# A change to a kernel

A Trainium2 kernel in raw Bass. Each change is traced through the code before it is run; then its result is given, and at the end why.

## The kernel

This version passes the check below. Parts that the changes do not touch are left out, as marked.

~~~python
from contextlib import ExitStack
import concourse.bass as bass
from concourse import mybir
P = 128
ALU = mybir.AluOpType
ACT = mybir.ActivationFunctionType
AX = mybir.AxisListType
F32 = mybir.dt.float32
BF16 = mybir.dt.bfloat16
I32 = mybir.dt.int32
U32 = mybir.dt.uint32
class Steps:
# ... lines 13 to 35 left out
def staggered(eng, count, depth, stages, turn=2):
    def edge(steps):
        for i in steps:
# ... lines 39 to 47 left out
def row_sums(nc, lanes, parts):
    tt = nc.vector.tensor_tensor
    each = list(enumerate(parts))
# ... lines 51 to 67 left out
def square_sums(nc, lanes, parts):
    tt = nc.vector.tensor_tensor
    each = [(l, acc, sq.rearrange("p t (w i) -> p t w i", w=8), out) for l, (acc, sq, out) in enumerate(parts)]
# ... lines 71 to 123 left out
def norm_and_project(nc, x_dram, xn_dram, mask_dram, kbias_dram, w, shared, load_ahead, qs_dram, ks_dram, vs_dram, ffn_dram, B, T, C, HEADS,
# ... lines 125 to 129 left out
    TT = 4
    CH = TT * P
    NT = B * T // P
    HT = NT // B
    N = B * T // CH
    NB = N // B
    D = C // HEADS
    E = w["Wr"].shape[1]
    SLOTS = 2
    NQ = vs_dram.shape[0] // B
    HQ = HEADS // NQ
# ... lines 141 to 151 left out
    SUM, NM, VAR, ROOT, REC, NSH, NSL, ZS, MASK = range(9)
# ... lines 153 to 199 left out
    with nc.Block() as block:
        @block.sync
        def _(sp):
# ... lines 203 to 219 left out
            def store(c):
# ... lines 221 to 235 left out
                for q in range(NQ):
                    sp.dma_start(vs_dram[b * NQ + q][:, u * TT:(u + 1) * TT],
# ... lines 238 to 255 left out
            sp.wait_ge(va_out, 16 * NQ * N)
# ... lines 257 to 261 left out
        def _(pool):
# ... lines 263 to 279 left out
            for c in range(N):
                for t0 in AFTER_VALUES.get(c, ()):
                    low(t0)
                last_part(c)
                for t0 in AFTER_OUTPUT.get(c, ()):
# ... lines 285 to 359 left out
        def _(act):
# ... lines 361 to 396 left out
            def take_values(c):
                if c == 0:
                    act.wait_ge(va_set, 1)
                wait(act, va_out, c * (16 * NQ))
# ... lines 401 to 413 left out
            for c in range(N):
                take(c)
                for t0 in AFTER_VALUES.get(c, ()):
# ... lines 417 to 423 left out
                for t0 in AFTER_OUTPUT.get(c, ()):
                    quotient(t0)
        @block.vector
        def _(dve):
# ... lines 428 to 503 left out
                        b2h[:, b:b + 1, :].to_broadcast([P, 2, C]), ALU.mult, ALU.add).then_inc(fo_ok, 1)
            means(0)
            means(1)
            squares(0)
            variances(0)
            roots(0)
            quotient(0)
            quotient(2)
            quotient(4)
            dve.wait_ge(w_in, 16 * 9)
            ts(bqs[:], bq[:], 0.25, None, ALU.mult).then_inc(consts_ok, 1)
            choose(0)
            quotient(6)
            for c in range(N):
                if c == NB:
                    choose(1)
                split(c)
                biased(c)
                for t0 in AFTER_VALUES.get(c, ()):
                    quotient(t0)
                if c == 0:
                    squares(1)
                elif c == 1:
                    variances(1)
                elif c == 2:
                    roots(1)
                elif c == N - 2:
                    zero_sums(0)
                elif c == N - 1:
                    zero_sums(1)
                    ts(st[:, MASK, :], st[:, ZS, :], 0.0, None, ALU.not_equal).then_inc(mask_ok, 1)
                output(c)
                for t0 in AFTER_OUTPUT.get(c, ()):
                    quotient(t0)
            dve.wait_ge(turned, 1)
            ts(kb[:], pg[0:NT, 0:P], -1.0, 2.0 ** 32, ALU.add, ALU.mult).then_inc(kb_ok, 1)
def attention(nc, qs_dram, ks_dram, vs_dram, kbias_dram, mask_dram, att_dram, slots_dram, x_dram, xn_dram, ffn_dram, gamma, x1_dram,
              ahead_a, ahead_r, B, T, C, HEADS, HV, ctx):
    sb = lambda name, shape, dt=F32: ctx.enter_context(nc.sbuf_tensor(name, shape, dt))
    ps = lambda name, shape, dt=F32: ctx.enter_context(nc.psum_tensor(name, shape, dt))
    sem = lambda name: nc.alloc_semaphore(name=name)
    D = C // HEADS
    HQ = 4
    NQ = B * HEADS // HQ
    QB = 512
    NB = T // QB
    KT = T // P
    RT, RC = P // 2, P // 2 - 3 * D
    NEG = -2.0 ** 32
    BF16_ONES = 0x3F803F80
    W1 = 512
    NS = 3
    first = []
    for qt in range(KT):
        for hh in range(0, HQ, 2):
            for i, k0 in enumerate(range(0, (qt + 1) * P, W1)):
                first.append((hh, qt, k0, min(W1, (qt + 1) * P - k0), i))
    groups = []
    for qb in range(NB):
        d = 4 * qb
        for kt in range(d):
            groups.append((qb, [(kt, 0, 512, 0)]))
        groups.append((qb, [(d, 0, 512, 0)]))
        groups.append((qb, [(d + 1, 128, 384, 0), (d + 3, 384, 128, 384)]))
        groups.append((qb, [(d + 2, 256, 256, 0)]))
    NG, N1 = len(groups), len(first)
    ends = [i for i, f in enumerate(first) if f[2] + f[3] == (f[1] + 1) * P]
    last = [max(g for g in range(NG) if groups[g][0] == qb) for qb in range(NB)]
    LAG, NP = 2, 3
    assert NG % NP == 0
    cost1 = [f[3] + 64 for f in first]
    width = [sum(p[2] for p in g[1]) + 64 for g in groups]
    done_at = [max(i for i, f in enumerate(first) if f[1] // 4 == qb) for qb in range(NB)]
    def lead(s):
        return min(0.52, 0.21 + 0.6 * s)
    def plan():
        steps, done, spent, passed, chain_, waiting = [], 0, 0.0, 0.0, [], []
        def chain_step():
            if chain_:
                k, m, qb = chain_.pop(0)
# ... lines 584 to 592 stand in the diff
                done += 1
                chain_step()
                chain_step()
# ... lines 596 to 606 stand in the diff
                if done == NQ * N1:
                    chain_step()
                if n < NQ:
# ... lines 610 to 615 stand in the diff
                    steps.append(("take", vn, last.index(vg), 0))
            if j >= LAG + 1:
                tn, tg = divmod(j - LAG - 1, NG)
                if tg in last:
                    steps.append(("turn", tn, last.index(tg), 0))
        assert done == NQ * N1 and not waiting and not chain_
        return steps
    steps = plan()
    uses = [(kind, n * {"first": N1, "rows": NB, "turn": NB}[kind] + a + 1)
            for kind, n, a, hh in steps if kind in ("first", "rows", "turn")]
    qa = sb("c_qa", [P, 2, HQ, T], BF16)
    ka = sb("c_ka", [P, 2, HQ, T], BF16)
    vh = sb("c_vh", [P, 2, KT, HQ, HV])
    prob = sb("c_prob", [P, NP, HQ, QB])
    osb = sb("c_osb", [P, QB])
    idf = sb("c_idf", [P, P])
    idb = sb("c_idb", [P, P], BF16)
    negk = sb("c_negk", [P, P], BF16)
    cut = sb("c_cut", [P, W1])
    spare = sb("c_spare", [P, 2, W1])
    mx = sb("c_mx", [P, HQ, KT, T // W1])
    nm = sb("c_nm", [P, HQ, KT])
    nr = sb("c_nr", [P, HQ, KT])
    msp = sb("c_msp", [P, HQ, 3, 4], BF16)
    mT = sb("c_mT", [12 * HQ, P], BF16)
    maskq = sb("c_maskq", [P, NQ, KT])
    rec = sb("c_rec", [P, 4, HQ])
    att = sb("c_att", [P, 2, KT, HQ * D])
    G = sb("c_gamma", [P, C])
    TT, NCH, NQB = 4, KT // 4, NQ // B
    part = sb("c_part", [P, NQB, TT, C // NQB])
    ff = sb("c_ff", [P, TT, C])
    stats = sb("c_stats", [P, KT, 6])
    mean, diff, var, root, one, scale = (sb(f"c_{n}", [P, KT]) for n in ("mean", "diff", "var", "root", "one", "scale"))
    g_in, part_in, ahead_in, sum_ok = sem("c_g_in"), sem("c_part_in"), sem("c_ahead_in"), sem("c_sum_ok")
    ahead_chain, x1_ok, x1_out = sem("c_ahead_chain"), sem("c_x1_ok"), sem("c_x1_out")
    A_, R_ = (a.rearrange("p c t e -> p (c t) e") for a in (ahead_a, ahead_r))
    pf = ps("c_pf", [P, 2, 2, W1])
    pst = ps("c_pst", [P, NS, QB])
    po = ps("c_po", [P, QB])
    main_in = [[sem(f"c_main_in{i}_{h}") for h in range(HQ)] for i in range(2)]
    rest_in = [sem(f"c_rest_in{i}") for i in range(2)]
    v_in = [sem(f"c_v_in{i}") for i in range(2)]
    mask_in = sem("c_mask_in")
    const_p = sem("c_const_p")
    main_ok, rest_ok = ([sem(f"c_{n}_ok{i}") for i in range(2)] for n in ("main", "rest"))
    ones_ok, mx_ok = sem("c_ones_ok"), sem("c_mx_ok")
    score_ok = sem("c_score_ok")
    exp_ok = sem("c_exp_ok")
    values_ok = sem("c_values_ok")
    first_ok = sem("c_first_ok")
    max_ok = sem("c_max_ok")
    split_ok = sem("c_split_ok")
    mturn_ok = sem("c_mturn_ok")
    mtake_ok = sem("c_mtake_ok")
    rows_in = sem("c_rows_in")
    take_ok = sem("c_take_ok")
    turn_ok = sem("c_turn_ok")
    att_ok = sem("c_att_ok")
    chain = sem("c_chain")
    chain2 = sem("c_chain2")
    att_out = [sem(f"c_att_out{i}") for i in range(2)]
    spare_ok = sem("c_spare_ok")
    NZ, XW = 24, slots_dram.shape[1]
    NSLOT = slots_dram.shape[0] // P
    TOP_K = 4
    zero = sb("c_zero", [P, NZ, XW])
    zero_ok, filled = sem("c_zero_ok"), sem("c_filled")
    main_at = [RT * (hh % 2) for hh in range(HQ)]
    rest_at = [RT - r for r in main_at]
    EVEN, ODD = slice(0, HQ, 2), slice(1, HQ, 2)
    words = lambda a, r0, s, heads: a[r0:r0 + RC, s, heads, :].bitcast(U32)
    with nc.Block() as block:
        @block.sync
        def _(sp):
            def load(m, s):
                of = lambda a, f, hh: a[f][(m * HQ + hh) * 3 * D:(m * HQ + hh + 1) * 3 * D]
                for hh in range(HQ):
                    r = slice(main_at[hh] + RC, main_at[hh] + RT)
                    sp.dma_start(qa[r, s, hh, :], of(qs_dram, 0, hh)).then_inc(main_in[s][hh], 16)
# ... lines 696 to 715 left out
            for n in range(NQ):
                b = n * HQ // HEADS
                sp.dma_start(maskq[:, n], mask_dram[:, b * KT:(b + 1) * KT]).then_inc(mask_in, 16)
            for kind, n, a, hh in steps:
                if kind == "rows":
# ... lines 721 to 723 left out
                elif kind == "values" and a == NG - 1 and n + 2 < NQ:
                    sp.wait_ge(values_ok, (n + 1) * NG)
                    load(n + 2, n % 2)
            for c in range(NCH):
                sp.wait_ge(x1_ok, c + 1)
                sp.dma_start(x1_dram.rearrange("(n p) c -> p n c", p=P)[:, c * TT:(c + 1) * TT, :], ahead_r[:, c]).then_inc(x1_out, 16)
            sp.wait_ge(x1_out, 16 * NCH)
        @block.gpsimd
        def _(pool):
# ... lines 733 to 776 left out
            for n in range(NQ):
# ... lines 778 to 782 left out
                if n == NQ - 3:
                    for i in range(2):
                        pool.wait_ge(att_out[i], 16 * NQB // 2)
                    for c in range(NCH):
                        sum_ahead(c)
            for i in range(2):
                pool.wait_ge(att_out[i], 16 * NQ // 2)
            pool.wait_ge(filled, 16 * (NSLOT // NZ))
        @block.tensor
        def _(pe):
            pe.wait_ge(const_p, 2)
            used = 0
            def free_slot():
                nonlocal used
                if used >= 2:
                    kind, count = uses[used - 2]
                    if kind == "first":
                        pe.wait_ge(max_ok, count)
                    elif kind == "rows":
# ... lines 802 to 806 left out
            for kind, n, a, hh in steps:
                s = n % 2
                if kind == "first":
# ... lines 810 to 819 left out
                elif kind == "rows":
# ... lines 821 to 824 left out
                elif kind == "score":
# ... lines 826 to 840 left out
                elif kind == "values":
# ... lines 842 to 854 left out
                elif kind == "turn":
# ... lines 856 to 859 left out
                    mm.then_inc(turn_ok, 1)
        @block.scalar
        def _(act):
            for kind, n, g, hh in steps:
                if kind != "score":
                    continue
                u = (n * NG + g) * HQ + hh
                w = sum(p[2] for p in groups[g][1])
                act.wait_ge(score_ok, u + 1)
                if hh == 0:
                    wait(act, values_ok, n * NG + g - (NP - 1))
                nc.scalar.activation(prob[:, g % NP, hh, 0:w], pst[:, u % NS, 0:w], ACT.Exp).then_inc(exp_ok, 1)
        @block.vector
        def _(dve):
            nc.vector.memset(mx[:], 0.0).then_inc(mx_ok, 1)
            for s in range(2):
                nc.vector.memset(words(qa, 0, s, EVEN), BF16_ONES).then_inc(main_ok[s], 1)
                nc.vector.memset(words(qa, RT, s, ODD), BF16_ONES).then_inc(main_ok[s], 1)
                nc.vector.memset(words(qa, RT, s, EVEN), 0).then_inc(rest_ok[s], 1)
                nc.vector.memset(words(qa, 0, s, ODD), 0).then_inc(rest_ok[s], 1)
            dve.wait_ge(mx_ok, 1)
            dve.wait_ge(const_p, 2)
            tt, ts = nc.vector.tensor_tensor, nc.vector.tensor_scalar
            step_a = Steps(dve, ahead_chain)
            def ahead_statistics(src, i):
                for t in (2 * i, 2 * i + 1):
                    ins = nc.vector.bn_stats(stats[:, t, :], src[:, t, :])
                if i == KT // 2 - 1:
                    step_a(ins)
            def ahead_variance(eps):
                me, qe, mo, qo = (stats[:, :, j] for j in (1, 2, 4, 5))
                tt(mean[:], me, mo, ALU.add)
                tt(diff[:], me, mo, ALU.subtract)
                step_a(tt(var[:], qe, qo, ALU.add))
                ts(mean[:], mean[:], 0.5, None, ALU.mult)
                tt(diff[:], diff[:], diff[:], ALU.mult)
                step_a(ts(var[:], var[:], 1.0 / C, eps, ALU.mult, ALU.add))
                step_a(nc.vector.scalar_tensor_tensor(var[:], diff[:], 0.25, var[:], ALU.mult, ALU.add))
                step_a(ts(one[:].bitcast(I32), var[:].bitcast(I32), 1, None, ALU.logical_shift_right))
                step_a(ts(one[:].bitcast(I32), one[:].bitcast(I32), 0x1fbd1df5, None, ALU.add))
            def ahead_scale():
                for _ in range(3):
                    step_a(nc.vector.reciprocal(root[:], one[:]))
                    step_a(tt(root[:], var[:], root[:], ALU.mult))
                    step_a(tt(root[:], root[:], one[:], ALU.add))
                    step_a(ts(one[:], root[:], 0.5, None, ALU.mult))
                step_a(nc.vector.reciprocal(scale[:], one[:]))
            def ahead_normalise(src, i):
                for t in (2 * i, 2 * i + 1):
                    ins = ts(A_[:, t, :], src[:, t, :], mean[:, t:t + 1], scale[:, t:t + 1], ALU.subtract, ALU.mult)
                if i == KT // 2 - 1:
                    step_a(ins)
            def ahead_residual(c, i):
                if i == 0:
                    if c == 0:
                        dve.wait_ge(g_in, 16)
                    step_a(tt(ahead_a[:, c], ahead_a[:, c], G[:].unsqueeze(1).to_broadcast([P, TT, C]), ALU.mult))
                else:
                    tt(ahead_r[:, c], ahead_a[:, c], ahead_r[:, c], ALU.add).then_inc(x1_ok, 1)
                    dve.wait_ge(x1_ok, c + 1)
            H = KT // 2
            def ahead(i):
                if i < H:
                    if i == 0:
                        dve.wait_ge(sum_ok, 2 * NCH)
                    ahead_statistics(A_, i)
                elif i == H:
                    ahead_variance(1e-8)
                elif i == H + 1:
                    ahead_scale()
                elif i < 2 * H + 2:
                    ahead_normalise(A_, i - H - 2)
                elif i < 3 * H + 2:
                    ahead_residual(*divmod(i - 2 * H - 2, 2))
                elif i < 4 * H + 2:
                    ahead_statistics(R_, i - 3 * H - 2)
                elif i == 4 * H + 2:
                    ahead_variance(1e-5)
                elif i == 4 * H + 3:
                    ahead_scale()
# ... lines 940 to 948 stand in the diff
                    slot = used % 2
                    used += 1
                if kind == "first":
                    fh, qt, k0, kn, part = first[a]
                    dve.wait_ge(first_ok, n * N1 + a + 1)
                    if k0 + kn == (qt + 1) * P:
                        e = n * len(ends) + ends.index(a)
                        if e >= 1:
                            dve.wait_ge(max_ok, (e - 1) // len(ends) * N1 + ends[(e - 1) % len(ends)] + 1)
                        for h in range(2):
                            ins = nc.vector.tensor_tensor_reduce(spare[:, h, 0:kn], pf[:, slot, h, 0:kn], cut[:, W1 - kn:], 1.0, 0.0,
                                                                 ALU.add, ALU.max, mx[:, fh + h, qt, part:part + 1])
                        ins.then_inc(max_ok, 1)
                    else:
                        nc.vector.tensor_reduce(mx[:, fh:fh + 2, qt, part], pf[:, slot, :, 0:kn], AX.X, ALU.max).then_inc(max_ok, 1)
                elif kind == "max":
                    of, base = slice(4 * a, 4 * a + 4), (n * NB + a) * 5
                    if hh == 0:
                        dve.wait_ge(max_ok, n * N1 + done_at[a] + 1)
                        nc.vector.tensor_reduce(nm[:, :, of], mx[:, :, of, :], AX.X, ALU.max).then_inc(chain, 1)
                    else:
                        dve.wait_ge(chain, base + hh)
                    if hh == 1:
                        nc.vector.tensor_scalar(nm[:, :, of], nm[:, :, of], 0.0, -1.0, ALU.max, ALU.mult).then_inc(chain, 1)
                    elif hh == 2:
                        nc.vector.tensor_copy(msp[:, :, 0, :], nm[:, :, of]).then_inc(chain, 1)
                    elif hh == 3:
                        tt(nr[:, :, of], nm[:, :, of], msp[:, :, 0, :], ALU.subtract).then_inc(chain, 1)
                    elif hh == 4:
                        nc.vector.tensor_copy(msp[:, :, 1, :], nr[:, :, of]).then_inc(chain, 1)
                    elif hh == 5:
                        tt(msp[:, :, 2, :], nr[:, :, of], msp[:, :, 1, :], ALU.subtract).then_inc(split_ok, 1)
                elif kind == "rows":
                    dve.wait_ge(mturn_ok, n * NB + a + 1)
                    wait(dve, rows_in, (n * NB + a) * 64)
                    nc.vector.tensor_copy(mT[:], pf[:, slot, 0, 0:P // 2].bitcast(BF16)[0:12 * HQ]).then_inc(mtake_ok, 1)
                elif kind == "take":
                    dve.wait_ge(values_ok, n * NG + (last[a] + 1))
                    wait(dve, turn_ok, n * NB + a)
                    nc.vector.tensor_copy(osb[:], po[:]).then_inc(take_ok, 1)
                elif kind == "turn":
                    if n == 0 and a == 0:
                        dve.wait_ge(mask_in, 16 * NQ)
                    dve.wait_ge(turn_ok, n * NB + (a + 1))
                    step = Steps(dve, chain2, n * (3 * NB) + 3 * a)
                    o = pf[:, slot, 0, :].rearrange("p (t h e) -> p t h e", t=4, h=HQ)
                    step(nc.vector.tensor_scalar(rec[:], o[:, :, :, D], 1e-30, None, ALU.max))
                    step(nc.vector.reciprocal(rec[:], rec[:]))
                    step(tt(rec[:], rec[:], over(maskq[:, n, a * 4:a * 4 + 4], HQ), ALU.mult))
                    if a == 0 and n >= 2:
# ... lines 999 to 1006 stand in the diff
    ps = lambda name, shape, dt=F32: ctx.enter_context(nc.psum_tensor(name, shape, dt))
    sem = lambda name: nc.alloc_semaphore(name=name)
    K, TT = C // P, 4
    CH = TT * P
    NCH = T // CH
    NQ = 4
    G = sb("d_gamma", [P, C])
    ident = sb("d_ident", [P, P])
    chunk_view = lambda t: t[:].rearrange("p a b -> p (a b)").rearrange("p (s t c) -> p s t c", s=2, t=TT)
    x, ff, x1, y1 = (chunk_view(t) for t in spare)
    xn = sb("d_xn", [P, 2, TT, C])
    at = sb("d_at", [P, 2, NQ, TT, C // NQ])
    o = sb("d_o", [P, 2, TT, C])
    stats = sb("d_stats", [P, 2, TT, 6])
    mv = sb("d_mv", [P, 2, 2, TT, 2])
    va, rt, rc, nq, nb = (sb(f"d_{n}", [P, 2, 2, TT]) for n in ("va", "rt", "rc", "nq", "nb"))
    xl = sb("e_xl", [P, K, B * M])
    NR, E = prob.shape[1], prob.shape[2]
    NP = C // 32
    L = T // M
    w = sb("e_w", [P, K, 3 * C])
    rw = sb("e_rw", [P, K, E])
    xs = sb("e_xs", [P, 2, K, CH])
    pT = ps("d_pT", [P, K, CH])
    pq = ps("e_pq", [P, 2, CH])
    pv = ps("e_pv", [P, 2, 2, C])
    pl = ps("e_pl", [P, NR, E])
    wp_in, xs_ok = sem("e_w_in"), sem("e_xs_ok")
    xs_out = [sem(f"e_xs_out{i}") for i in range(2)]
    l_ok, prob_ok = sem("e_logits"), sem("e_prob")
    pq_ok, pv_ok = sem("e_pq_ok"), sem("e_pv_ok")
    q_ok, k_ok, v_ok, ls_ok = sem("e_q_ok"), sem("e_k_ok"), sem("e_v_ok"), sem("e_ls_ok")
    w_in, id0, id_ok = sem("d_w_in"), sem("d_id0"), sem("d_id_ok")
    rest_in = [sem(f"d_rest_in{i}") for i in range(2)]
    in_ok = [sem(f"d_in{i}") for i in range(2)]
    chain = [sem(f"d_chain{i}") for i in range(5)]
    o_ok, normed = sem("d_o_ok"), sem("d_normed")
    var_ok = [sem(f"d_var_ok{i}") for i in range(2)]
    root_ok = [sem(f"d_root_ok{i}") for i in range(2)]
    scale_ok = [sem(f"d_scale_ok{i}") for i in range(2)]
    lm_ok, lm_out = sem("e_lm_ok"), sem("e_lm_out")
    x1_ok, y1_ok = sem("d_x1_ok"), sem("d_y1_ok")
    turn_ok = sem("d_turn_ok")
    x1_out = [sem(f"d_x1_out{i}") for i in range(2)]
    y1_out = [sem(f"d_y1_out{i}") for i in range(2)]
    N = B * NCH
    ahead_out = sem("d_ahead_out")
    place = lambda a, n: a.rearrange("(n p) c -> p n c", p=P)[:, n * TT:(n + 1) * TT, :]
    def in_turn(stages):
        for i in range(N + 1):
            for lag, count, body in stages:
                if 0 <= i - lag < count:
                    body(i - lag)
    with nc.Block() as block:
        @block.sync
        def _(sp):
            def load_attention(m):
                s, n = m % 2, NCH + m
                wait(sp, o_ok, m - 1)
                sp.dma_start(xn[:, s], place(xn_dram, n)).then_inc(in_ok[s], 16)
                for q in range(NQ):
                    sp.dma_start(at[:, s, q], att_dram[:, NQ + q, m * TT:(m + 1) * TT, :]).then_inc(in_ok[s], 16)
            def load_rest(m):
                s, n = m % 2, NCH + m
# ... lines 1071 to 1094 stand in the diff
                def body(m):
                    act.wait_ge(var_ok[i], m + 1)
                    nc.scalar.activation(rt[:, i, m % 2], va[:, i, m % 2], ACT.Sqrt).then_inc(root_ok[i], 1)
                return body
            def normalise(i, src, dst, done):
                def body(m):
                    s = m % 2
                    act.wait_ge(scale_ok[i], m + 1)
                    if i == 1 and m >= 2:
                        act.wait_ge(turn_ok, NCH + m - 1)
                        act.wait_ge(y1_out[s], m // 2 * 16)
                    for t in range(TT):
                        ins = nc.scalar.activation(dst[:, s, t, :], src[:, s, t, :], ACT.Identity, bias=nb[:, i, s, t:t + 1],
                                                   scale=nq[:, i, s, t:t + 1])
                    ins.then_inc(done, 1)
                return body
            def take(n):
                act.wait_ge(turn_ok, n + 1)
                wait(act, l_ok, n - 1)
                wait(act, ls_ok, (n - 1) * 2)
                wait(act, xs_out[n % 2], n // 2 * 16)
                nc.scalar.copy(xs[:, n % 2], pT[:]).then_inc(xs_ok, 1)
            def take_queries(n):
                b, u = divmod(n, NCH)
                if n == NCH:
                    act.wait_ge(ahead_out, 16 * NCH)
                for i in range(2):
                    act.wait_ge(pq_ok, n * 4 + (i + 1))
                    nc.scalar.activation(QT[:, b * K + i, u * CH:(u + 1) * CH], pq[:, i, :], ACT.Copy,
                                         scale=0.25).then_inc(q_ok, 1)
                for i in range(2):
                    act.wait_ge(pq_ok, n * 4 + (2 + i + 1))
                    nc.scalar.copy(KT[:, b * K + i, u * CH:(u + 1) * CH], pq[:, i, :]).then_inc(k_ok, 1)
            def take_values(n):
                b, u = divmod(n, NCH)
                for i in range(2):
                    act.wait_ge(pv_ok, n * 2 + (i + 1))
                    dst = V1[:, b, :, u * TT + 2 * i:u * TT + 2 * i + 2, :].rearrange("p q t e -> p t q e")
                    nc.scalar.copy(dst, pv[:, i].rearrange("p t (q e) -> p t q e", q=NP)).then_inc(v_ok, 1)
            def store(m):
                act.wait_ge(x1_ok, m + 1)
                act.dma_start(place(x1_dram, NCH + m), x1[:, m % 2]).then_inc(x1_out[m % 2], 16)
            def store_normed(m):
                act.wait_ge(y1_ok, m + 1)
                act.dma_start(place(rows_dram, NCH + m), y1[:, m % 2]).then_inc(y1_out[m % 2], 16)
            in_turn([(0, N, take), (1, N, take_queries), (1, NCH, normalise(0, o, o, normed)), (2, NCH, root(1)), (0, NCH, root(0)),
                     (2, NCH, store), (1, N, take_values), (3, NCH, normalise(1, x1, y1, y1_ok)), (4, NCH, store_normed)])
            for s in range(2):
                act.wait_ge(x1_out[s], 16 * NCH // 2)
                act.wait_ge(y1_out[s], 16 * NCH // 2)
            act.wait_ge(l_ok, N)
            nc.scalar.activation(prob[:], pl[:], ACT.Sigmoid).then_inc(prob_ok, 1)
        @block.tensor
        def _(pe):
            pe.wait_ge(id_ok, 1)
            def turn(n):
                wait(pe, xs_ok, n)
                if n < NCH:
                    src = ahead[:, n]
                else:
                    pe.wait_ge(y1_ok, n - NCH + 1)
                    src = y1[:, n % 2]
                for k in range(K):
                    for t in range(TT):
                        mm = nc.tensor.transpose(pT[:, k, t * P:(t + 1) * P], src[:, t, k * P:(k + 1) * P], ident[:])
                mm.then_inc(turn_ok, 1)
            def products(n):
                s = n % 2
                pe.wait_ge(xs_ok, n + 1)
                if n == 0:
                    pe.wait_ge(wp_in, 32)
                for i in range(4):
                    if i < 2:
                        wait(pe, k_ok, n * 2 + (i - 1))
                    else:
                        pe.wait_ge(q_ok, n * 2 + (i - 1))
                    for k in range(K):
                        mm = nc.tensor.matmul(pq[:, i % 2, :], w[:, k, i * P:(i + 1) * P], xs[:, s, k, :],
                                              start=(k == 0), stop=(k == K - 1))
                    mm.then_inc(pq_ok, 1)
                for t in range(TT):
                    if t % 2 == 0:
                        wait(pe, v_ok, n * 2 + (t // 2 - 1))
                    for k in range(K):
                        mm = nc.tensor.matmul(pv[:, t // 2, t % 2, :], xs[:, s, k, t * P:(t + 1) * P], w[:, k, 2 * C:],
# ... lines 1180 to 1182 left out
                for t in range(TT):
                    for k in range(K):
                        mm = nc.tensor.matmul(pl[:, n * TT + t, :], xs[:, s, k, t * P:(t + 1) * P],
                                              rw[:, k, :], start=(k == 0), stop=(k == K - 1))
                mm.then_inc(l_ok, 1)
            in_turn([(0, N, turn), (1, N, products)])
# ... lines 1189 to 1196 left out
        def _(dve):
            tt, ts = nc.vector.tensor_tensor, nc.vector.tensor_scalar
            def steps(i, m, per_chunk):
# ... lines 1200 to 1223 left out
            def attended(m):
                s = m % 2
                step = steps(0, m, 3)
                dve.wait_ge(in_ok[s], m // 2 * 80 + 80)
                wait(dve, x1_ok, m - 1)
                ins = tt(o[:, s].rearrange("p t (q e) -> p q t e", q=NQ), at[:, s],
                         xn[:, s].rearrange("p t (q e) -> p q t e", q=NQ), ALU.add)
# ... lines 1231 to 1233 left out
            def normed_attention(m):
                coefficients(steps(1, m, 5), 0, m % 2, m)
            def sum_up(m):
                s = m % 2
                step = steps(4, m, 2)
# ... lines 1239 to 1248 left out
                statistics(steps(2, m, 3), x1[:, s], 1, s, 1e-5)
            def second_norm(m):
                wait(dve, y1_ok, m - 1)
                coefficients(steps(3, m, 5), 1, m % 2, m)
            def pool_rows(n):
                b, u = divmod(n, NCH)
                dve.wait_ge(xs_ok, n + 1)
                for k in range(K):
                    nc.vector.tensor_reduce(xl[:, k, b * M + u * (CH // L):b * M + (u + 1) * (CH // L)],
                                            xs[:, n % 2, k, :].rearrange("p (l n) -> p l n", n=L), AX.X, ALU.add).then_inc(ls_ok, 1)
            in_turn([(1, NCH, normed_attention), (2, NCH, sum_up), (0, NCH, attended), (1, N, pool_rows), (3, NCH, second_norm)])
# ... lines 1260 to 1265 left out
def landmarks_and_kernel3(nc, QL, KL, KS, KTb, Vb, VTb, qbd, KT, V1, tbd, e_bias, comb, rank, picked, ends, place, share, GR, TOPG, TOPK, SCALE, T, M, D, NPR, ctx):
# ... lines 1267 to 1291 left out
    NR, E = comb.shape[1], comb.shape[2]
# ... lines 1293 to 1305 left out
    total, ahead, until = (sb(f"r_{n}", [P, E, NR]) for n in ("total", "ahead", "until"))
# ... lines 1307 to 1327 left out
    with nc.Block() as block:
# ... lines 1329 to 1476 left out
        def _(dve):
# ... lines 1478 to 1492 left out
            def group_scores():
# ... lines 1494 to 1497 left out
                for n, (i, j) in enumerate(pairs):
# ... lines 1499 to 1507 left out
            def count(val, n, items):
                for i0 in items:
                    for after in (True, False):
                        part = []
                        for l, i in enumerate((i0, i0 + 1)):
                            cols = slice(i + 1, n) if after else slice(0, i)
                            if cols.stop > cols.start:
                                part.append((l, i, cols))
                        for l, i, cols in part:
                            me = val[:, :, i:i + 1].to_broadcast([P, NR, cols.stop - cols.start])
                            lanes(l, tt, tmp[:, l, :, cols], me, val[:, :, cols], ALU.is_ge if after else ALU.is_gt)
# ... lines 1519 to 1541 left out
            def take_counts(n, bm, r):
                if n == COUNT:
# ... lines 1544 to 1546 left out
                    lanes(1, nc.vector.tensor_copy, ahead[:], turned(as_rows(pairs_of(0))))
# ... lines 1548 to 1550 left out
            def count_ahead():
# ... lines 1552 to 1554 left out
                both(tt, ahead[:], ahead[:], until[:], ALU.add)
                both(tt, ahead[:], ahead[:], total[:], ALU.subtract)
            def count_tiles():
# ... lines 1558 to 1563 left out
                both(tt, ahead[:], ahead[:], over(start[:], NR), ALU.add)
# ... lines 1565 to 1567 left out
            def find_places(ranks):
                for k in ranks:
                    of_choice(placef[:, k], ahead[:].rearrange("p e t -> p t e"), k)
                    both(nc.vector.tensor_copy, place[:, k], placef[:, k])
# ... lines 1572 to 1637 left out
def inverse(nc, KTb, Vb, VTb, tbd, W, comb, rank, ends, place, share, owner, rows_dram, xrows, slots_dram, early, TOPK, NPR, ITERS,
# ... lines 1639 to 1642 left out
    NG, M = NPR // 4, VTb.shape[2]
# ... lines 1644 to 1648 left out
    NR, E = comb.shape[1], comb.shape[2]
# ... lines 1650 to 1655 left out
    before = sb("r_before", [1, NT, E])
# ... lines 1657 to 1664 left out
    with nc.Block() as block:
        @block.sync
        def _(sp):
            for i, part in enumerate((slice(0, NR // 4), slice(NR // 4, NR))):
                sp.dma_start(xrows[:, part, 0:C], rows_dram.rearrange("(n p) c -> p n c", p=P)[:, part]).then_inc(rows_in[i], 16)
        @block.gpsimd
        def _(pool):
# ... lines 1672 to 1677 left out
            for i, v in enumerate((7.0, 15.0, 13.0)):
# ... lines 1679 to 1684 left out
            for k in range(-(-early // NR)):
# ... lines 1686 to 1692 left out
                for t in range(min(NR, early - k * NR)):
                    if k == 0 and t in (0, NR // 4):
                        pool.wait_ge(rows_in[t // (NR // 4)], 16)
                    scatter(nc, slots_dram, place[:, k, t:t + 1], xrows[:, t, :]).then_inc(sent, 16)
            pool.wait_ge(sent, 16 * early)
        @block.tensor
        def _(pe):
            def iteration(it):
                plan = ((KTb, Vb), (Vb, KTb), (At, X), (At, X), (VTb, B3), (B3, VTb))
                for i, (lhs, rhs) in enumerate(plan):
# ... lines 1703 to 1779 left out
def kernel1(nc, QT, KS, W, wproj, x1_dram, load_ahead, place, share, xrows, slots_dram, early, B, T, C, M, D, ctx):
# ... lines 1781 to 1783 left out
    assert B == 2
    K = C // P
    H8, H = P // D, C // D
    NT = T // P
    N, DEPTH = B * NT, 8
# ... lines 1789 to 1792 left out
    d = sb("k_d", [P, 2, H, M])
    e = sb("k_e", [P, 2, H, M])
    en = sb("k_en", [P, 2, H, M])
    et = sb("k_et", [P, 2, H // 2, P])
    mx, sm, rs = (sb(f"k_{n}", [P, 2, H]) for n in ("mx", "sm", "rs"))
    svt = sb("k_svt", [P, 2, K, P])
    x1 = sb("k_x1", [P, 2, C])
    p1 = ps("k_p1", [P, 2, H, M])
    pt = ps("k_pt", [P, H // 2, P])
# ... lines 1802 to 1806 left out
    TOPK, NR = place.shape[1], place.shape[2]
# ... lines 1808 to 1811 left out
    with nc.Block() as block:
# ... lines 1813 to 1821 left out
        def _(pool):
# ... lines 1823 to 1830 left out
            def send(n, u, s):
                for i in range(early + n * per, min(early + n * per + per, TOPK * NR)):
# ... lines 1833 to 1839 left out
                    scatter(nc, slots_dram, place[:, k, t:t + 1], xrows[:, t, :]).then_inc(sent, 16)
# ... lines 1841 to 1847 left out
        def _(pe):
# ... lines 1849 to 1861 left out
            def turn(n, u, s):
                wait(pe, n_ok, n + 1)
                wait(pe, ta_ok, n)
                for i in range(H // 2):
                    mm = nc.tensor.transpose(pt[:, i, :], en[:, s, 2 * i:2 * i + 2, :].rearrange("p h m -> p (h m)"), ident[:])
                mm.then_inc(t_ok, 1)
            def values(n, u, s):
                wait(pe, ta_ok, n + 1)
                wait(pe, va_ok, n)
                for k in range(K):
                    for g in range(4):
                        mm = nc.tensor.matmul(pv[32 * g:32 * g + 32, k, :], W[:, s * (H // 2) + k * 4 + g, :],
# ... lines 1874 to 1935 left out
def experts(nc, turned_dram, gu, d, w_in, owner, y4_space, x2, slots_dram, parts_dram, out_dram, N, C, I, E, NSH,
# ... lines 1937 to 1939 left out
    K, CH, TT = C // P, 512, 4
    NCH, NR = N // CH, N // P
# ... lines 1942 to 1948 left out
    xT = sb("x_xT", [P, NCH, K, CH])
# ... lines 1950 to 1953 left out
    xs = sb("x_xs", [P, 2, 2, K, P])
# ... lines 1955 to 1961 left out
    py = ps[:, 4:8].rearrange("p (s b) (t c) -> p s (b t) c", s=2, c=C)
# ... lines 1963 to 1967 left out
    xT_in = [sem(f"x_xT_in{i}") for i in range(NCH)]
# ... lines 1969 to 1971 left out
    t_ok, xs_ok, gu_ok, sg_ok, hh_ok, hp_ok, ht_ok, yp_ok, yr_ok = (
        sem(f"x_{n}") for n in ("t_ok", "xs_ok", "gu_ok", "sg_ok", "hh_ok", "hp_ok", "ht_ok", "yp_ok", "yr_ok"))
# ... lines 1974 to 1978 left out
    NQ = NCH * NSH
    with nc.Block() as block:
        @block.sync
        def _(sp):
            for n in range(NU):
# ... lines 1984 to 1987 left out
                if n % 8 == 7 and n // 8 < NCH:
                    sp.dma_start(xT[:, n // 8], turned_dram[n // 8]).then_inc(xT_in[n // 8], 16)
            for i in range(YB):
                sp.wait_ge(back[i], 32 * (NU // YB))
            for c in range(NCH):
# ... lines 1993 to 2010 left out
        def _(pe):
# ... lines 2012 to 2014 left out
            for n in range(NU + 3):
                if n < NU:
                    mine[n] = [pe.value_load(owner[0:1, 2 * n + i:2 * n + i + 1], min_val=0, max_val=E - 1) for i in range(2)]
                    pe.wait_ge(xr_in[n % RB], 16 * (n // RB + 1))
                    if n >= 2:
                        pe.wait_ge(xs_ok, n - 1)
# ... lines 2021 to 2025 left out
                if 0 <= m < NU:
                    pe.wait_ge(xs_ok, m + 1)
                    if m >= 2:
                        pe.wait_ge(hh_ok, m - 1)
                    for i in range(2):
                        e = mine[m][i]
                        for k in range(K):
                            mm = nc.tensor.matmul(pgu[:, m % 2, i, :], xs[:, m % 2, i, k, :],
# ... lines 2034 to 2055 left out
            for q in range(NQ + 1):
                if q < NQ:
# ... lines 2058 to 2080 left out
        def _(act):
            for n in range(NU + 1):
                if n < NU:
# ... lines 2084 to 2086 left out
                    nc.scalar.copy(xs[:, n % 2], pT[:, n % 2]).then_inc(xs_ok, 1)
# ... lines 2088 to 2096 left out
            for q in range(NQ):
# ... lines 2098 to 2104 left out
            store(NCH - 2)
            store(NCH - 1)
            for s in range(2):
                act.wait_ge(out_ok[s], 16 * NCH // 2)
        @block.vector
        def _(dve):
# ... lines 2111 to 2155 left out
            for q in range(NQ + 1):
                if q < NQ:
# ... lines 2158 to 2166 left out
def two_layers(nc, x, Wq, bq, Wk, bk, Wv, bv, gamma, beta, Wr, br, W1, b1, W2, b2, w_qkv, w_proj, router_wT, e_bias,
               gate_w, up_w, down_w, sh_gate_w, sh_up_w, sh_down_w, out):
    B, T, C = x.shape
    N = B * T
    HEADS, HV = 16, 32
    DA = C // HEADS
    NQ = B * HEADS // 4
    NPR = B * HEADS // 2
    M, ITERS = 64, 6
    E, GROUPS, TOP_GROUPS, TOP_K, SCALE = 16, 4, 2, 4, 2.5
    I = gate_w.shape[2]
    NSH = sh_gate_w.shape[1]
    flat = lambda a: a.rearrange("b t c -> (b t) c")
    dram = lambda name, shape, dt=F32: nc.dram_tensor(name, shape, dt).ap()
# ... lines 2181 to 2185 left out
    vs = dram("s_vs", [NQ, P, T // P, 4, HV])
    ffn = dram("s_ffn", [N, C])
    att = dram("s_att", [P, NQ, T // P, 4 * DA])
# ... lines 2189 to 2191 left out
    rows_dram = dram("s_rows", [N, C])
# ... lines 2193 to 2197 left out
    with ExitStack() as kept:
# ... lines 2199 to 2203 left out
        QT = kept.enter_context(nc.sbuf_tensor("QT", [P, B * C // P, T], F32))
        ahead_r, ahead = (QT[:, i * C // P:(i + 1) * C // P].rearrange("p k t -> p (k t)").rearrange("p (n t c) -> p n t c", t=4, c=C)
                          for i in range(2))
        with nc.cleanup_on_exit():
            with ExitStack() as c:
                attention(nc, rows(qs), rows(ks), vs, kbias, mask, att, slots, flat(x), xn, ffn, gamma, x1, ahead, ahead_r,
                          B, T, C, HEADS, HV, c)
        with nc.cleanup_on_exit():
            with ExitStack() as layer:
                place = layer.enter_context(nc.sbuf_tensor("place", [P, TOP_K, N // P], I32))
# ... lines 2214 to 2216 left out
                with ExitStack() as lm:
# ... lines 2218 to 2221 left out
                    KT = xrows[:].rearrange("p n c -> p (n c)")[:, 0:B * C // P * T].rearrange("p (a t) -> p a t", t=T)
                    with ExitStack() as k23:
# ... lines 2224 to 2231 left out
                        with ExitStack() as kv:
# ... lines 2233 to 2236 left out
                            with ExitStack() as c:
                                join_and_project(nc, flat(x), xn, att, ffn, gamma, x1, rows_dram, turned, w_qkv, router_wT, ahead, QT, KT, V1,
                                                 QL, KL, comb, (k2T, inv, invT, qbd), B, T, C, M, c)
                            with ExitStack() as c:
                                landmarks_and_kernel3(nc, QL, KL, KS, *stacked, qbd, KT, V1[:].rearrange("p b q t e -> p (b q) t e"), tbd, e_bias, comb, rank, picked, ends, place, share, GROUPS,
                                        TOP_GROUPS, TOP_K, SCALE, T, M, DA, NPR, c)
                        with ExitStack() as c:
                            inverse(nc, *stacked, tbd, W, comb, rank, ends, place, share, owner, rows_dram, xrows, slots, EARLY, TOP_K, NPR, ITERS, c)
                    gu, d, w_in, load = expert_weights(nc, gate_w, up_w, down_w, sh_gate_w, sh_up_w, sh_down_w, C, I, E, NSH, lm)
                    with ExitStack() as c:
                        kernel1(nc, QT, KS, W, w_proj, x1, load, place, share, xrows, slots, EARLY, B, T, C, M, DA, c)
# ... lines 2248 to 2253 left out
def kernel(**inputs):
# ... lines 2255 to 2269 left out
    for name in _INS:
        v = _np.ascontiguousarray(a[name])
        arrays[f"in_{name}_dram"] = v
        args.append(nc.dram_tensor(f"in_{name}_dram", v.shape, _mybir.dt.from_np(v.dtype), kind="ExternalInput").ap())
    shape = a['L0_attn_x'].shape
    args.append(nc.dram_tensor("out_0_dram", shape, _mybir.dt.float32, kind="ExternalOutput").ap())
# ... lines 2276 to 2278 left out
~~~

## The check

Each version is built for the chip and then run in the instruction-level simulator with its race detector on. The run must end, and the outputs must be finite and agree with the reference within bounds. A version can fail by a data race, a semaphore race, a deadlock, NaN or inf, wrong values, a read of memory that it has not written, or a refusal by the build. The simulator fills memory that was never written with NaN and refuses most reads of bytes that still belong to an earlier tile. The race detector takes semaphore waits and drains, with what follows from them, as order. Queue order serves between TensorE's matmuls and transposes, except in the row-tile case below; on another engine it does not order a compute instruction's write after an earlier compute instruction's read, whatever the distance. It also counts as data races, when nothing orders them, two engines on one PSUM bank and 32-partition quadrant, reads included; two matmuls from different row tiles of one tiling mode into one bank and quadrant; and two Pool instructions in which different Q7 cores both read or both write the same 16 partitions, the cores being counted from each operand's start partition. A wait on an engine's compute instruction covers its earlier compute instructions. Most reads of SBUF or PSUM bytes last written under another tensor's name are refused, padding included.

## Change 1, to the kernel above

~~~diff
--- before.py
+++ after.py
@@ -584,9 +584,10 @@
                 steps.append(("max", m, qb, k))
                 if k == 5:
                     waiting.append((len(steps), m, qb))
-        def first_steps(due):
+        def first_steps(due, most):
             nonlocal done, spent
-            while done < NQ * N1 and spent + cost1[done % N1] / sum(cost1) / 2 <= due:
+            stop = min(NQ * N1, done + most)
+            while done < stop and spent + cost1[done % N1] / sum(cost1) / 2 <= due:
                 m, i = divmod(done, N1)
                 steps.append(("first", m, i, 0))
                 spent += cost1[i] / sum(cost1)
@@ -596,11 +597,14 @@
                 if i in done_at:
                     chain_.extend((k, m, done_at.index(i)) for k in range(6))
                     chain_step()
+        first_steps(lead(0), N1)
         for j in range(NQ * NG + LAG + 1):
             n, g = divmod(j, NG)
+            most = 1 if n else 3
+            first_steps(passed + lead(passed), most)
             for hh in range(HQ):
-                if n < NQ:
-                    first_steps(passed + lead(passed))
+                if hh:
+                    first_steps(passed + lead(passed) - ((0.04, 0.02, 0.04)[hh - 1] if n else 0), most)
                 if waiting and (len(steps) >= waiting[0][0] + 6 or n == NQ):
                     _, m, qb = waiting.pop(0)
                     steps.append(("rows", m, qb, 0))
@@ -610,6 +614,7 @@
                     steps.append(("score", n, g, hh))
                     passed += width[g] / sum(width) / HQ
             if LAG <= j < NQ * NG + LAG:
+                first_steps(passed + lead(passed), 1)
                 vn, vg = divmod(j - LAG, NG)
                 steps.append(("values", vn, vg, 0))
                 if vg in last:
@@ -940,9 +945,13 @@
                 else:
                     ahead_normalise(R_, i - 4 * H - 4)
             LAST = max(j for j, s in enumerate(steps) if s[0] in ("first", "max", "rows"))
+            tall = [2] * H + [6, 9] + [2] * H
+            tall = tall + [4] * H + tall
+            after = [j for j, s in enumerate(steps) if s[0] == "score" and j > LAST]
+            due = {j: sum(tall) * (i + 1) / (len(after) - 10) for i, j in enumerate(after)}
             slices = used = 0
             for j, (kind, n, a, hh) in enumerate(steps):
-                if kind == "score" and j > LAST and hh % 2 == 0 and slices < 5 * H + 4:
+                while slices < len(tall) and sum(tall[:slices + 1]) <= due.get(j, 0):
                     ahead(slices)
                     slices += 1
                 if kind in ("first", "rows", "turn"):
@@ -999,8 +1008,7 @@
                         dve.wait_ge(att_out[n % 2], 16 * (n // 2))
                     dst = att[:, n % 2, a * 4:a * 4 + 4, :].rearrange("p t (h d) -> p t h d", d=D)
                     tt(dst, o[:, :, :, 0:D], rec[:].unsqueeze(3).to_broadcast([P, 4, HQ, D]), ALU.mult).then_inc(att_ok, 1)
-            for i in range(slices, 5 * H + 4):
-                ahead(i)
+            assert slices == len(tall) == 5 * H + 4
 def join_and_project(nc, x_dram, xn_dram, att_dram, ffn_dram, gamma, x1_dram, rows_dram, turned_dram, wqkv, router_w, ahead, QT, KT,
                      V1, QL, KL, prob, spare, B, T, C, M, ctx):
     sb = lambda name, shape, dt=F32: ctx.enter_context(nc.sbuf_tensor(name, shape, dt))
@@ -1071,24 +1079,27 @@
                 wait(sp, x1_ok, m - 1)
                 sp.dma_start(x[:, s], place(x_dram, n)).then_inc(rest_in[s], 16)
                 sp.dma_start(ff[:, s], place(ffn_dram, n)).then_inc(rest_in[s], 16)
-            def store_turned(n):
-                sp.wait_ge(xs_ok, n + 1)
-                sp.dma_start(turned_dram[n], xs[:, n % 2]).then_inc(xs_out[n % 2], 16)
+            load_attention(0)
             sp.dma_start(w[:], wqkv.rearrange("(k p) n -> p k n", p=P)).then_inc(wp_in, 16)
             sp.dma_start(rw[:], router_w.rearrange("(k p) e -> p k e", p=P)).then_inc(wp_in, 16)
-            load_attention(0)
             sp.dma_start(G[:], gamma.unsqueeze(0).to_broadcast([P, C])).then_inc(w_in, 16)
             load_rest(0)
-            for n in range(NCH):
-                sp.dma_start(place(rows_dram, n), ahead[:, n]).then_inc(ahead_out, 16)
             load_attention(1)
-            in_turn([(1, NCH - 1, lambda m: load_rest(m + 1)), (2, NCH - 2, lambda m: load_attention(m + 2)), (1, N, store_turned)])
-            for s in range(2):
-                sp.wait_ge(xs_out[s], 16 * N // 2)
-            sp.wait_ge(ahead_out, 16 * NCH)
+            load_rest(1)
+            for m in range(2, NCH):
+                load_attention(m)
+                load_rest(m)
         @block.gpsimd
         def _(pool):
             set_identity(nc, pool, ident, id0, id_ok)
+            for n in range(N):
+                pool.wait_ge(xs_ok, n + 1)
+                pool.dma_start(turned_dram[n], xs[:, n % 2]).then_inc(xs_out[n % 2], 16)
+                if n < NCH:
+                    pool.dma_start(place(rows_dram, n), ahead[:, n]).then_inc(ahead_out, 16)
+            for s in range(2):
+                pool.wait_ge(xs_out[s], 16 * N // 2)
+            pool.wait_ge(ahead_out, 16 * NCH)
         @block.scalar
         def _(act):
             def root(i):
~~~

### Trace

1. Hunks in order.
 - `first_steps` gains `most`, capping "first" steps per call. It touches only the order of `steps`, and so the order in which PE, DVE and SP use `pf` slots.
 - One uncapped call now precedes the j loop, one call sits at each group head, and hh 1..3 calls are lowered by 0.04/0.02/0.04 when n ≥ 1.
 - A further call precedes "values".
 - `ahead` slices on DVE are placed by the weights `tall` and the table `due`.
 - The tail loop of slices becomes an assert.
 - In `join_and_project`, SP keeps only loads, reordered. The `turned_dram` and `rows_dram` stores, with `xs_out` and `ahead_out`, move to Pool.

2. Sizes. B=2 and HEADS=16 give NQ=8 in attention. T is not printed. `NG % NP == 0` with NB=4 gives NG=3+7+11+15=36, so T=2048, KT=16, H=8, NCH=4 is the working case. N1=2·4·(1+2+3+4)=80, sum(cost1)=39936, sum(width)=19712.

3. Does the plan still place each "rows" before the scores that need its qb? If not, PE would hold a score whose rows come later in its own queue: deadlock. By spent fraction, qb0..3 finish at 0.077, 0.269, 0.577, 1.0. Scores of qb1..3 begin at passed 0.075, 0.266, 0.575. For n=0 the due formula at each boundary is as before, with extra calls at the same `passed`. The cap of 3 does not bind: an hh adds about 0.0041·1.6=0.0066, below one wide step of 0.0144. So the same steps stand before each rows check as in the passing plan.

4. For n ≥ 1 the lead is 0.52 and the cap is one. A wide first is worth 284 width units and a group 576, so about two are needed per group. The values call and the next group head supply two at full due; hh 2 catches up at 394 units behind. The tightest need is qb3. Its last first needs passed·19712 ≥ 9320 (mod n). Group k of qb2 begins at 5248+576k: k=7 at 9280 (too low), and k=8 at 9856. So it is issued at the values call ending k=7. In a middle n the next head's first gives max k=1,2; hh 2 of k=8 (10144−394=9750 ≥ 9604) gives 3,4; the values call at 10432 gives 5. Rows follows in group k=9, and qb3 starts at k=11.

5. Last n=7: no further firsts, so `if done == NQ * N1: chain_step()` must drain one per hh. k=0 falls with the last first; group 8 gives 1..4; group 9 hh 0 gives 5 and records len L. Then come four scores and one values, which is 5 steps at group 10 hh 0: not yet 6. That hh's score makes six, and at hh 1 the rows step is appended. qb3's first score is one group head later. The margin is three score slots, but the order holds. This closes on `len(steps) >= waiting[0][0] + 6`.

6. Could rows fall after the next chain overwrites `msp`? The next chain's k=2 on qb0 comes with the ninth first of the next m. After k=5 (third first) rows comes at the first check at least six steps on, by which time only about three more firsts have been issued. DVE "rows" waits `mturn_ok`, so PE has read `msp` by then. The `mx` rewrites keep their count relation to the chain, because each first still calls `chain_step()` twice, and k≥1 waits `chain`.

7. Could a first of m=n+2 precede values of n in PE order, while SP's load waits `values_ok (n+1)*NG`? spent ≥ n+2 needs passed ≥ about n+1.48, whereas values of n end two groups after n+1. No cycle. `pf` slots: PE's `uses` and DVE's `used` are both taken from `steps` in order, so slots agree under any interleave.

8. `ahead` placement. `len(tall)` = (2H+2)+H+(2H+2) = 5H+4 = 44; the middle `[4] * H` matches residual indices 2H+2..3H+1, as 2·NCH=H. LAST is rows at n=7, group 20, hh 1, so `after` holds that hh's score onward, about 63 entries. `due` reaches sum(tall) ten scores before the end, and later entries exceed it, so the while loop issues all 44 and the assert passes. Non-score steps give due 0 and issue none. Several slices back to back: each ends its dependent groups by `step_a` or `dve.wait_ge(x1_ok, c + 1)`, and their mutual order is the same. `ahead(0)` waits `sum_ok`, which Pool raises in its n=5 body, behind attention output of turns already earlier on DVE. Pool's left-out lines 733–782 are not seen.

9. SP in join. Order: attention 0, w, rw, G, rest 0, attention 1, rest 1, then (attention m, rest m) for 2, 3. `load_attention(2)` waits `o_ok` ≥ 1; `load_rest(2)` waits `x1_ok` ≥ 1; `load_attention(3)` waits `o_ok` ≥ 2. DVE trip i=2 runs normed_attention(1), sum_up(0), attended(2): sum_up(0) needs rest 0, already issued; attended(2) needs attention 2, queued ahead of the `x1_ok` wait. Trip i=3: sum_up(1) needs rest 1, issued without a wait; attended(3) needs attention 3, behind `x1_ok` ≥ 1, met at i=2. No cycle. `in_ok[s]` threshold 80 then 160: a second batch on a slot starts only after the first batch's consumer, so the counts cannot mix.

10. `load_rest(1)` earlier writes slot 1 of `x` and `ff`, which no earlier access in this block uses. Slot reuse by m=2, 3 keeps the guard `wait(sp, x1_ok, m - 1)`. Lines 1239–1248 with the increment are left out, but the guard itself is unmoved.

11. Pool stores. For n=0: wait `xs_ok` 1, store xs slot 0, store ahead[:,0]; n=3 completes four `ahead_out`, 64; n=7 is the last. ACT's take(n) waits `xs_out[n % 2]` for n//2·16: take(2) needs 16 from store 0; take(4) needs 32 from stores 0 and 2; take(7) needs 48 from 1, 3, 5. Store n waits only take(n). Two stores on one `xs_out` semaphore never overlap, as store n+2 needs take(n+2), which waited for store n.

12. `ahead` is part of QT, which batch 1 overwrites. `act.wait_ge(ahead_out, 16 * NCH)` at n=NCH requires all four full counts, and Pool issues the fourth after take(3). No cycle, no race. The Trainium skill's DMA page says that only the full count of 16 means landed; the waits use full multiples.

13. Legality: plain F32 copies SBUF to HBM from GpSimd use the software generator, which the DMA page allows. Rows are 1 KiB or longer, so descriptors are few. Ends: Pool waits both `xs_out` at 64 and `ahead_out` at 64, replacing SP's removed waits, so later blocks read finished DRAM. SP's loads are all awaited by their consumers. PE's `id_ok` comes before Pool's loop, so identity is not delayed.

14. Weighing: no fault found. The riskiest spot is the last n's rows step, closed by the six-step count in step 5; next is the QT overwrite, closed by `act.wait_ge(ahead_out, 16 * NCH)`. The forecast is that the version passes, with some doubt from the left-out Pool lines and the inferred T.

Verdict before the run: it passes the check (chance of passing: 87 in 100).

### Result

The version passed the check. It also gave the right result on a Trainium2 chip.

## Why change 1 passed

A near version deadlocked:

~~~text
DeadlockException: Deadlock detected!
simulate(): machine quiescent with 8 timeline(s) still parked — deadlock:
  Core 0: PE waits for SP, SP waits for DVE, DVE waits for PE.
  Core 0: PE is stuck at I-3651 (EventSemaphore, just before kernel.py:839): c_rows_in (Sem135) is 64 and must be >= 128. SP I-3071 (DMACopy, kernel.py:716) would add 16, but SP is stuck at it; 123 more instructions would add to it.
  Core 0: SP is stuck at I-3071 (DMACopy, kernel.py:716): c_mtake_ok (Sem134) is 1 and must be >= 2. DVE I-13070 (TensorCopy, kernel.py:992) would add 1, but comes 9 instructions after I-13059, where DVE is stuck; 30 more instructions would add to it.
[cut]
~~~

From that version to this one:

~~~diff
--- before.py
+++ after.py
@@ -601,8 +601,9 @@
         for j in range(NQ * NG + LAG + 1):
             n, g = divmod(j, NG)
-            first_steps(passed + lead(passed), 1)
+            most = 1 if n else 3
+            first_steps(passed + lead(passed), most)
             for hh in range(HQ):
                 if hh:
-                    first_steps(passed + lead(passed) - (0.04, 0.02, 0.04)[hh - 1], 1)
+                    first_steps(passed + lead(passed) - ((0.04, 0.02, 0.04)[hh - 1] if n else 0), most)
                 if waiting and (len(steps) >= waiting[0][0] + 6 or n == NQ):
                     _, m, qb = waiting.pop(0)
~~~

The riskiest place is the order of `steps` at n = 0. Query block 1 needs its "rows" step before its first score, group 3.

In this version the last block-1 "first" falls at group 1, hh 1, where passed 0.0365 gives 0.21 + 1.6·0.0365 = 0.268 against 0.262 needed. Three more firsts finish the six "max" steps by the head of group 2. Seven steps then follow, so `len(steps) >= waiting[0][0] + 6` holds at group 3, hh 0, and rows enters just ahead of that score. What keeps this is `if n else 0`: no reduction at n = 0. The cap `most` does not decide it, as no call in groups 0 to 2 issues more than one first.

In the near version the reductions 0.04, 0.02 and 0.04 hold that last first back to group 2's head at the earliest. The sixth chain step, k = 5, comes no earlier than group 3's head, with none of the six spacing steps passed. Scores therefore precede rows in PE's queue.

The message fits: `c_rows_in` is 64 and must be 128, the second rows. SP lacks `c_mtake_ok` 2, and DVE's copy lies beyond where it waits for PE, likely on `first_ok`. The rule comes from the code and message: PE runs `steps` in order, so a score must not precede the rows it waits for. The run also passed on the chip.

The trace in hindsight. Step 3 decided it: it asked the question the near version fails, and tied n = 0 to the earlier due formula.

- Step 1, "PE, DVE and SP use `pf` slots": SP uses none, as `pf` is in PSUM, which a DMA cannot reach; SP follows `steps` only for the rows copies and the loads.
- Step 3, "an hh adds about 0.0041·1.6=0.0066": that is only the 320-wide group. A 576-wide group gives 0.0073·1.6 = 0.0117, still below 0.0144.
- Step 14, "The riskiest spot is the last n's rows step": that has three score slots to spare. At n = 0, block 1, rows directly precedes the score, with seven steps against six; block 2 does the same with exactly six.

The inferred T fits the message: 4 + 1 + 123 = 128 row loads is 32 rows, so NQ·NB = 32. The left-out Pool lines in step 8 and the left-out `x1_ok` lines in step 10 were taken on trust; the result shows no fault there.

To carry over. When a change delays or caps work in a planned step list that in-order engines share, recount at the earliest, shortest lead whether each producer step still precedes its first consumer, including any spacing rule between them.
